# A change to a kernel

A Trainium2 kernel in raw Bass. Each change is traced through the code before it is run; then its result is given, and at the end why.

## The inputs

From the reference program:

~~~python
kernel_name = 'mk_hybrid_d1_jaxref_r8_65fd55'
~~~

The reference program's inputs, by name, type and shape:

~~~text
L0_attn_a_x: float32 [4, 1024, 128]
L0_attn_a_conv_w: float32 [128, 1, 4]
L0_attn_a_conv_b: float32 [128]
L0_attn_a_qk_w: float32 [256, 128]
L0_attn_a_v_w: float32 [256, 128]
L0_attn_a_g_w: float32 [256, 128]
L0_attn_a_g_b: float32 [256]
L0_attn_a_o_w: float32 [128, 256]
L0_attn_a_ln_g: float32 [128]
L0_attn_a_ln_b: float32 [128]
L0_attn_a_freqs: float32 [16, 16]
L0_attn_a_gamma: float32 [16, 1, 1]
L0_attn_b_Wq: float32 [128, 128]
L0_attn_b_Wk: float32 [128, 128]
L0_attn_b_Wv: float32 [128, 128]
L0_attn_b_Wo: float32 [128, 128]
L0_ffn_wqkv: float32 [2, 128, 1536]
L0_ffn_q_scale: float32 [2, 64]
L0_ffn_k_scale: float32 [2, 64]
L0_ffn_wo: float32 [2, 512, 128]
L0_ffn_ln_g: float32 [2, 128]
L0_ffn_ln_b: float32 [2, 128]
L0_ffn_w1: float32 [2, 128, 682]
L0_ffn_b1: float32 [2, 682]
L0_ffn_w2: float32 [2, 341, 128]
L0_ffn_b2: float32 [2, 128]
~~~

## The kernel

This version passes the check below. Parts that the changes do not touch are left out, as marked.

~~~python
import math
from contextlib import ExitStack
import concourse.bass as bass
from concourse import mybir
P = 128
NB, T = 4, 1024
NT = T // P
PAD = 4
EPS = 1e-5
F32 = mybir.dt.float32
F32R = mybir.dt.float32r
BF16 = mybir.dt.bfloat16
ALU = mybir.AluOpType
ACT = mybir.ActivationFunctionType
AX_X = mybir.AxisListType.X
DEPTH = 2
NH, DH = 8, 64
INNER = NH * DH
NPAIR = NH // 2
WIN = 64
WK = P + WIN
HID_DIM = P * 4 * 2 // 3
NHC = 3
HC = -(-HID_DIM // NHC)
QUAD = 4
NQ = NH // QUAD
NSTEP = NB * NQ
LAG = 3
PR = 4
CT = 2
TABLES = 1 + 10 * CT + 1
BH, BD = 16, 8
BG = 4
NG = NB * BH // BG
PARTS = 2
TERMS = PARTS * PARTS * BD
NPAR, NPR = 2, 2
HROWS = P // NPAR
OFFSETS = HROWS - PARTS
VCOLS = 32
RING = 3
MAX_TILES = (4, 7, 6, 5, 3, 2, 1, 0)
MAX_SPLIT = 4
TURN_SLOT = 5
# ... lines 45 to 50 stand in the diff
        self.sem, self.per, self.credit = sem, per, credit
    def at(self, g, k):
        return g * self.per + (self.credit + k)
def allocators(nc, ctx, prefix):
    def sb(name, shape, dt=F32):
        return ctx.enter_context(nc.sbuf_tensor(prefix + name, shape, dt))
    def ps(name, shape, dt=F32):
        return ctx.enter_context(nc.psum_tensor(prefix + name, shape, dt))
    def sem(name):
        return nc.alloc_semaphore(prefix + name)
    return sb, ps, sem
class Norm:
    def __init__(self, sem, keep, chunks, banks, dst, rs, sq):
        self.keep, self.chunks, self.banks = keep, chunks, banks
        self.dst, self.rs, self.sq = dst, rs, sq
        self.s_centred = sem("n_centred")
        self.s_squared = sem("n_squared")
        self.s_copied = sem("n_copied")
        self.s_var = sem("n_var")
        self.s_ln = sem("n_ln")
        self.s_rstd = sem("n_rstd")
        self.s_out = sem("n_out")
    def tensor(self, pe, source, ready=None):
        for c in range(self.chunks + 1):
            if c < self.chunks:
                if ready:
                    ready(pe, c)
                if c >= 2:
                    pe.wait_ge(self.s_copied, c - 1)
                pe.matmul(self.banks[c % 2][:, :], self.keep["centre"][:, :], source(c),
                          start=True, stop=True).then_inc(self.s_centred, 1)
            if c >= 1:
                v = c - 1
                pe.wait_ge(self.s_squared, v + 1)
                if v >= 2:
                    pe.wait_ge(self.s_ln, v - 1)
                pe.matmul(self.banks[2 + v % 2][:, :], self.keep["mean"][:, :], self.sq[:, v % 2, :],
                          start=True, stop=True).then_inc(self.s_var, 1)
    def scalar(self, act):
        for c in range(self.chunks + 1):
            if c < self.chunks:
                act.wait_ge(self.s_copied, c + 1)
                if c >= 2:
                    act.wait_ge(self.s_var, c - 1)
                act.activation(self.sq[:, c % 2, :], self.dst(c), ACT.Square).then_inc(self.s_squared, 1)
            if c >= 1:
                v = c - 1
                act.wait_ge(self.s_var, v + 1)
                act.activation(self.rs(v), self.banks[2 + v % 2][:, :], ACT.Ln,
                               bias=self.keep["eps"][:, :]).then_inc(self.s_ln, 1)
        for c in range(self.chunks):
            act.wait_ge(self.s_ln, self.chunks)
            act.activation(self.rs(c), self.rs(c), ACT.Exp, scale=-0.5).then_inc(self.s_rstd, 1)
    def vector(self, dve):
        for c in range(self.chunks):
            dve.wait_ge(self.s_centred, c + 1)
            dve.tensor_copy(self.dst(c), self.banks[c % 2][:, :]).then_inc(self.s_copied, 1)
        for c in range(self.chunks):
            dve.wait_ge(self.s_squared, self.chunks)
            dve.wait_ge(self.s_rstd, c + 1)
            dve.tensor_tensor(self.dst(c), self.dst(c), self.rs(c), ALU.mult).then_inc(self.s_out, 1)
def half_columns(buffer, pad=0):
    return lambda c: buffer[:, c // 2, pad + c % 2 * 512:pad + (c % 2 + 1) * 512]
def ffn_stage(nc, d, keep, stage):
    X, ident, identb = keep["X"], keep["ident"], keep["identb"]
    with nc.cleanup_on_exit(), ExitStack() as ctx:
        sb, ps, sem = allocators(nc, ctx, f"ffn{stage}_")
        Y = sb("Y", [P, NB, PAD + T])
        U = sb("U", [P, 2, NB, 1 + P])
        Wqkv = sb("Wqkv", [P, DEPTH, 3, INNER])
        Wo = sb("Wo", [P, DEPTH, NPAIR, P])
        W1 = sb("W1", [P, DEPTH, 2, NHC, HC])
        W2 = sb("W2", [HC, DEPTH, NHC, P])
        B1 = sb("B1", [HC, DEPTH, 2, NHC])
        COLS = sb("COLS", [P, DEPTH, 3])
        QS = sb("QS", [P, DEPTH, 2, DH])
        rope = sb("rope", [P, DEPTH, 2, NT, 2, DH])
        masks = sb("masks", [P, 2, 2, P], BF16)
        H1 = sb("H1", [P, 2, NB, P])
        SQ = sb("SQ", [P, 2, NH, DH])
# ... lines 131 to 144 left out
        PT = sb("PT", [P, 2, NPAIR, P])
# ... lines 146 to 161 left out
        scores, negmax, probs, rden, normed = (
            sem(n) for n in ("scores", "negmax", "probs", "rden", "normed"))
# ... lines 164 to 176 left out
        def mlp_at(i, phase):
# ... lines 178 to 181 left out
            at, lag = ahead[phase]
            if phase == "w2" and g - lag == LAST - 1:
                at = 2
            return g - lag if k == at and 0 <= g - lag < DEPTH * NT else None
# ... lines 186 to 207 left out
        def _(sp):
# ... lines 209 to 246 left out
            sp.dma_start(COLS[:, :, :], d["columns"].rearrange("a p n -> p a n")).then_inc(s_mlp_w, 16)
# ... lines 248 to 262 left out
        def _(pe):
            xt = X[:, :].rearrange("p (b t) -> p b t", b=NB)
            def norm_centre(t):
# ... lines 266 to 268 left out
                elif t >= 2:
# ... lines 270 to 272 left out
            def norm_mean(t):
# ... lines 274 to 276 left out
                elif t >= 2:
                    pe.wait_ge(n_ln, t - 1)
                pe.matmul(mean_bank(t), keep["mean"][:, :], nsq[t % 2][:, :], start=True, stop=True).then_inc(n_var, 1)
            def fold_bias():
                pe.wait_ge(s_mlp_w, 16 * 3)
                pe.wait_ge(n_ln, EARLY)
                for l in range(DEPTH):
                    for h in range(2):
                        for j in range(NHC):
                            at = (l * 2 + h) * NHC + j
                            last = pe.matmul(m_ps[0:HC, 0, at:at + 1], W1[:, l, h, j, :], COLS[:, l, 1:2],
# ... lines 288 to 323 left out
            def score(x):
# ... lines 325 to 346 left out
                last.then_inc(scores, 1)
# ... lines 348 to 381 left out
            for i in STEPS:
# ... lines 383 to 433 left out
                if g is not None:
# ... lines 435 to 443 left out
                    elif g >= 1:
# ... lines 445 to 477 left out
        def _(act):
# ... lines 479 to 496 left out
            def exps(x, e):
# ... lines 498 to 520 left out
            for i in STEPS:
# ... lines 522 to 567 left out
                if real(i):
                    exps(i, 0)
                    exps(i, 1)
                if real(i + 1):
                    x = i + 1
                    act.wait_ge(turned, 2 * x + 1)
                    if x >= 2:
                        act.wait_ge(scores, x - 1)
# ... lines 576 to 582 left out
        def _(dve):
# ... lines 584 to 605 left out
            for i in STEPS:
# ... lines 607 to 667 left out
                if real(i):
                    dve.wait_ge(scores, i + 1)
# ... lines 670 to 702 left out
                if real(i + 1):
# ... lines 704 to 706 left out
                    if x >= NB:
                        dve.wait_ge(scores, x - NB + 1)
# ... lines 709 to 755 left out
def attn_a_stage(nc, d, keep):
    X, ident = keep["X"], keep["ident"]
    with nc.cleanup_on_exit(), ExitStack() as ctx:
# ... lines 759 to 849 left out
        def _(pe):
# ... lines 851 to 862 left out
            def gate(n):
                b, c = n // CT, n % CT
                pe.wait_ge(conv, 3 * (b + 1))
                for h in range(2):
                    if c:
                        pe.wait_ge(gated, 2 * (n - 1) + h + 1)
                    elif b:
# ... lines 870 to 899 left out
            def e_product(j):
# ... lines 901 to 904 left out
                elif j == NHALF - 2:
                    pe.wait_ge(q_ready, 2 * NU)
                elif j:
# ... lines 908 to 964 left out
        def _(act):
# ... lines 966 to 1023 left out
            def angle_step(c, i):
# ... lines 1025 to 1027 left out
                elif i == 1:
# ... lines 1029 to 1086 left out
        def _(dve):
# ... lines 1088 to 1099 left out
            at = 1
            for i in range(10):
                n = 1 << i
                for c in range(CT):
                    dve.wait_ge(s_tab, at - c)
                    dve.tensor_scalar(decay[:, c, n:2 * n], decay[:, c, 0:n], gpow[:, i, c:c + 1], None, ALU.mult)\
                       .then_inc(s_tab, 1)
                    at += 1
            dve.wait_ge(s_tab, at)
            dve.tensor_scalar(decay1[:, :, :], decay[:, :, :], 1e-6, None, ALU.add).then_inc(s_tab, 1)
            assert at + 1 == TABLES
# ... lines 1111 to 1214 left out
def attn_b_stage(nc, d, keep):
    X = keep["X"]
    with nc.cleanup_on_exit(), ExitStack() as ctx:
# ... lines 1218 to 1230 left out
        NX = sb("NX", [P, 2, 3, NPAR, NPR, 4])
        NP = sb("NP", [P, 2, PARTS, NPAR * NPR, 2, 4], F32R)
        zeros = sb("zeros", [P, BG, 4])
        MT = sb("MT", [PARTS * BG * NT, 2, P])
        PT = sb("PT", [P, PRING, BG, 512])
# ... lines 1236 to 1240 left out
        qk_dram = nc.dram_tensor("attn_b_qk_parts", (2, PARTS, NB * P, T), F32, kind="Internal").ap()
# ... lines 1242 to 1262 left out
        SETS, LOADS, ROWS, WLOADS = 2 + 2 * NPAR, 2 * NPAR * PARTS, NPAR * PARTS, 3
# ... lines 1264 to 1267 left out
        def max_units(slot):
            i = MAX_TILES[slot]
            if i == 0:
                return [(par, P, [(0, 0, pr) for pr in range(NPR)] + [(4, 1, pr) for pr in range(NPR)])
                        for par in range(NPAR)]
            units = []
            for c in range(1 if i <= 4 else 2):
                packed = (i, c) in ((1, 0), (5, 1))
                width = min(512, (i + 1) * P - c * 512)
                for group in ([range(NPR)] if packed else [[pr] for pr in range(NPR)]):
                    units += [(par, width, [(i, c, pr) for pr in group]) for par in range(NPAR)]
            return units
# ... lines 1280 to 1282 left out
        def width(s):
            return piece(s)[1] - piece(s)[0]
# ... lines 1285 to 1287 left out
        def exp_units(s):
            n = NPR if width(s) <= 256 else 1
            return [(pr, n) for pr in range(0, NPR, n)]
# ... lines 1291 to 1293 left out
        for n in range(-2, NG + 1):
            for slot in range(NT):
                m = max_group(n, slot)
                units = range(0 if m is None else len(max_units(slot)))
# ... lines 1298 to 1303 left out
            for s in range(NPIECE if 0 <= n < NG else 0):
                for u in range(len(exp_units(s))):
# ... lines 1306 to 1311 left out
        diagonals = [s for s in range(NPIECE) if diagonal(s)]
        def last_max(m):
            slot = MAX_SPLIT - 1
            return s1_at[m, slot, len(max_units(slot)) - 1]
        def last_exp(n, s):
            return s2_at[n, s, len(exp_units(s)) - 1]
# ... lines 1318 to 1323 left out
        def first_units():
            return sum(len(max_units(slot)) for slot in range(NT))
# ... lines 1326 to 1329 left out
        def _(sp):
# ... lines 1331 to 1346 left out
            def load(m):
# ... lines 1348 to 1351 left out
                for w, dst in enumerate((QS, KS)):
                    if m and w:
                        sp.wait_ge(s_parts_out[1], 16 * (m // 4 + 1))
                    for par in range(NPAR):
                        lo = (m * NPAR + par) * BD * NPR
                        for a in range(PARTS):
                            at = par * HROWS + a * PARTS * BD
# ... lines 1359 to 1363 left out
                            sp.dma_start(dst[at:at + PARTS * BD, m % RING, :, :].rearrange("p q t -> p (q t)").bitcast(F32),
# ... lines 1365 to 1381 left out
            def rows(m):
                sp.wait_ge(s1_read, s1_at["turn", m] + 1)
                for par in range(NPAR):
                    for a in range(PARTS):
                        at = par * HROWS + OFFSETS + a
                        of = (a * NPAR + par) * NPR * NT
                        sp.dma_start(QS[at:at + 1, m % RING, :, :].rearrange("a q t -> a (q t)").bitcast(F32),
# ... lines 1389 to 1399 left out
            for n in range(NG):
# ... lines 1401 to 1409 left out
                if n + RING < NG:
                    sp.wait_ge(s2_mm, last_exp(n, NPIECE - 1) + 1)
# ... lines 1412 to 1418 left out
        def _(pe):
# ... lines 1420 to 1430 left out
            def product(b, w, i, h):
# ... lines 1432 to 1436 left out
                elif b == 1:
                    pe.wait_ge(turned, 4 * w + 4 + 2 * h + i + 1 if w else 4 + 2 * i + h + 1)
                elif (b, w) == (2, 0):
                    pe.wait_ge(turned, 12 + 2 * h + i + 1)
                elif b:
# ... lines 1442 to 1457 left out
            def projection_piece(k):
                if k < 4:
                    value_product(*divmod(k, 2))
                    return
                b, k = divmod(k - 4, PIECES)
# ... lines 1463 to 1479 left out
            for c in range(4, 8):
                w, h = divmod(c - 4, 2)
# ... lines 1482 to 1487 left out
            def mask(at, par, kind, half, n, first):
                rows = rows_for(par, HROWS)
                pe.matmul(at, causal[rows, kind, half, 0:P],
                          causal[rows, kind, half:half + 1, P:P + HROWS].broadcast_to([HROWS, n, HROWS]), start=first,
                          stop=True, skip_group_check=True)
            def max_unit(m, slot, u):
                k = s1_at[m, slot, u]
                par, width, segments = max_units(slot)[u]
                bank = s1_ps[k % S1_BANKS]
                n = len(segments)
                wait(pe, s1_read, k + 1 - S1_BANKS)
                i, c, _ = segments[0]
                diagonal = c * 512 + width == (i + 1) * P
                if diagonal:
                    at = bank[:, 0:n * width].rearrange("p (q w) -> p q w", q=n)
                    for half in range(2):
                        lo = width - P + half * HROWS
                        mask(at[:, :, lo:lo + HROWS], par, 0, half, n, half == 0)
                rows = rows_for(par, OFFSETS)
                for q, (i, c, pr) in enumerate(segments):
                    last = pe.matmul(bank[:, q * width:(q + 1) * width], QS[rows, m % RING, pr, i * P:(i + 1) * P],
                                     KS[rows, m % RING, pr, c * 512:c * 512 + width], start=not diagonal, stop=True,
                                     skip_group_check=True)
                last.then_inc(s1_mm, 1)
            def turn_unit(m):
                k = s1_at["turn", m]
                pe.wait_ge(s1_read, k + 1 - S1_BANKS)
                pe.wait_ge(parts, PARTS * (m + 1))
                pe.matmul(s1_ps[k % S1_BANKS][0:PARTS * BG * NT, 0:P],
                          NP[:, m % 2, :, :, :, :].rearrange("p a g h i -> p (a g h i)").bitcast(F32),
                          keep["ident"][:, :], start=True, stop=True).then_inc(s1_mm, 1)
            def exp_unit(n, s, u):
                k = s2_at[n, s, u]
                half, j = PIECES_OF[s]
                first, pack = exp_units(s)[u]
                lo, hi = piece(s)
                w = hi - lo
                wait(pe, probs, k - 1)
                if (n, s, u) == (0, 0, 0):
                    pe.wait_ge(held, 4 * (NB - 2))
                if (s, u) == (0, 0):
                    pe.wait_ge(s_rows[n % 2], 16 * ROWS * (n // 2 + 1))
                bank = [s2_ps[k % 2][:, par * 512:par * 512 + pack * w] for par in range(NPAR)]
                masked = n < SELECTS and diagonal(s)
                if masked:
                    for h in range(2):
                        for par in range(NPAR):
                            at = bank[par].rearrange("p (q w) -> p q w", q=pack)[:, :, h * HROWS:(h + 1) * HROWS]
                            mask(at, par, 1, h, pack, h == 0)
                for q in range(pack):
                    for par in range(NPAR):
                        rows = rows_for(par, HROWS)
                        last = pe.matmul(bank[par][:, q * w:(q + 1) * w],
                                         KS[rows, n % RING, first + q, j * P:(j + 1) * P],
                                         QS[rows, n % RING, first + q, lo:hi], start=not masked and q == 0, stop=True,
                                         skip_group_check=True)
                last.then_inc(s2_mm, 1)
            def value_block(n, s):
                half, j = PIECES_OF[s]
                if (n, s) == (0, 0):
                    pe.wait_ge(v_copied, 2 * NB)
                if s == 0:
                    pe.wait_ge(vq, n + 1)
                if j == 0:
                    wait(pe, o_read[1 - half], n + half)
                pe.wait_ge(probs, last_exp(n, s) + 1)
                if n >= SELECTS and diagonal(s):
                    pe.wait_ge(s_masked, len(diagonals) * (n - SELECTS) + diagonals.index(s) + 1)
                lo, hi = piece(s)
                for g in range(BG):
                    last = pe.matmul(o_ps[VCOLS * g:VCOLS * (g + 1), lo - half * 512:512], VQ[:, n % 2, g, j, :],
                                     PT[:, (n * NPIECE + s) % PRING, g, 0:hi - lo], start=(j == 0),
                                     stop=(j == 4 * half + 3), skip_group_check=True)
                last.then_inc(pv, 1)
            def output_unit(b, half):
                k = s1_at["out", b, half]
                wait(pe, s1_read, k + 1 - S1_BANKS)
                pe.wait_ge(s_scaled, 2 * b + half + 1)
                pe.matmul(s1_ps[k % S1_BANKS][:, :], Wo[:, :], OA[:, b % 2, half * 512:(half + 1) * 512],
                          start=True, stop=True).then_inc(s1_mm, 1)
            FIRST = first_units() - NT
            def begin_maxima(m, slot, u):
                if u == 0 and slot == MAX_SPLIT:
# ... lines 1571 to 1593 stand in the diff
                                begin_maxima(m, slot, v)
# ... lines 1595 to 1601 stand in the diff
                        m = max_group(n, slot)
                        if m is not None:
                            begin_maxima(m, slot, v)
                            max_unit(m, slot, v)
                        if (slot, v) == (TURN_SLOT, 0) and n == -1:
                            turn_unit(0)
                        if m == 0 and v:
                            before, first = first, first + 1
                            for k in range((2 * PIECES + 4) * before // FIRST, (2 * PIECES + 4) * first // FIRST):
                                projection_piece(k)
                if n == NG:
                    for s in range(NPIECE - PLAG, NPIECE):
                        value_block(NG - 1, s)
                for b in range(NB):
                    if n == final_step(b):
                        for half in range(2):
                            output_unit(b, half)
                return first
            first = 0
            for n in range(-2, NG + 1):
                first = step(n, first)
        @block.scalar
        def _(act):
            act.preload_act_table_set("natural_log_exp_and_others")
            def square(c):
                act.wait_ge(n_centred, c + 1)
                if c >= 2:
                    act.wait_ge(n_var, c - 1)
                act.activation(n_sq[:, c % 2, :], s1_ps[c % 2][:, :], ACT.Square).then_inc(n_squared, 1)
            def rstd(c):
                act.wait_ge(n_var, c + 1)
                if c >= 2:
                    act.wait_ge(n_out, c - 1)
                act.activation(n_rs[:, c % 2, :], var_ps[c % 2][:, :], ACT.Ln, bias=keep["eps"][:, :]).then_inc(n_ln, 1)
                act.wait_ge(n_ln, c + 1)
                act.activation(n_rs[:, c % 2, :], n_rs[:, c % 2, :], ACT.Exp, scale=-0.5).then_inc(n_rstd, 1)
            def first_part(b, w):
                act.wait_ge(rsum, 2 * b + w + 1)
                wait(act, s_parts_out[w], 16 * b)
                if b == 1:
                    act.wait_ge(s_first_rows, 16 * 2)
                act.activation(RP[:, w, 0, :], work_buffers(b, w)[0], ACT.Copy).then_inc(upper, 1)
            def hold(b, w):
                if b == 2:
                    act.wait_ge(v_mm, 2 * (2 + w))
                else:
                    act.wait_ge(lower, 2 + w + 1)
                for i in range(2):
                    act.wait_ge(ab_mm, 8 * b + 4 * w + 2 * i + 2)
                    act.activation(work_buffers(b, w)[i], s2_ps[i][:, :], ACT.Copy).then_inc(held, 1)
            def copy_values(b):
                for half in range(2):
                    act.wait_ge(v_mm, 2 * b + half + 1)
                    act.activation(VB[:, 4 * b:4 * b + 4, 4 * half:4 * half + 4, :, :]
                                   .rearrange("p g t h e -> p t g (h e)"),
                                   o_ps[:, :].rearrange("p (t g x) -> p t g x", t=4, g=BH // BG), ACT.Copy)\
                       .then_inc(v_copied, 1)
            for c in range(2):
                square(c)
            for c in range(2):
                rstd(c)
            first_part(0, 0)
            for c in range(2, 4):
                square(c)
            rstd(2)
            rstd(3)
            first_part(0, 1)
            for c in range(4, 6):
                square(c)
            for c in range(4, 8):
                if c >= 6:
                    square(c)
                rstd(c)
            first_part(1, 0)
            copy_values(0)
            first_part(1, 1)
            copy_values(1)
            hold(2, 0)
            copy_values(2)
            hold(2, 1)
# ... lines 1682 to 1692 left out
            def copy_out(n, half):
                act.wait_ge(pv, pv_at[n, (3, NPIECE - 1)[half]] + 1)
# ... lines 1695 to 1698 left out
            def exp_unit(n, s, u):
                k = s2_at[n, s, u]
                first, pack = exp_units(s)[u]
                w = width(s)
                at = n * NPIECE + s
                act.wait_ge(s2_mm, k + 1)
                if u == 0 and at >= PRING:
                    act.wait_ge(pv, pv_at[divmod(at - PRING, NPIECE)] + 1)
                bank = s2_ps[k % 2][:, :].rearrange("p (r x) -> p r x", r=NPAR)[:, :, 0:pack * w]
                out = PT[:, at % PRING, NPAR * first:NPAR * (first + pack), 0:w]
                if pack > 1:
                    bank = bank.rearrange("p r (q w) -> p r q w", q=pack)
                    out = out.rearrange("p (q r) w -> p r q w", r=NPAR)
                act.activation(out, bank, ACT.Exp).then_inc(probs, 1)
            for n in range(NG):
                for s in range(NPIECE):
                    for u in range(len(exp_units(s))):
                        exp_unit(n, s, u)
                        if (s, u) == (PLAG - 1, 0) and n >= 1:
# ... lines 1718 to 1726 left out
                        if (s, u) == (3 + PLAG, 0):
# ... lines 1728 to 1737 left out
        def _(dve):
# ... lines 1739 to 1767 left out
            for c in range(4, NCH):
                w, h = divmod(c - 4, 2)
# ... lines 1770 to 1772 left out
            def max_unit(m, slot, u):
                k = s1_at[m, slot, u]
                par, width, segments = max_units(slot)[u]
# ... lines 1776 to 1780 left out
                bank = s1_ps[k % S1_BANKS][:, 0:n * width]
                if i == 0:
                    at, bank = NX[:, m % 2, 0:3:2, par, :, 0], bank.rearrange("p (c q w) -> p c q w", c=2, q=NPR)
                else:
                    at = NX[:, m % 2, 2 if c else i // 4, par, pr:pr + n, i % 4]
                    bank = bank.rearrange("p (q w) -> p q w", q=n)
                dve.tensor_reduce(at, bank, AX_X, ALU.max, negate=True).then_inc(s1_read, 1)
# ... lines 1788 to 1808 left out
            for n in range(-2, NG + 1):
                closing = [b for b in range(NB - 1) if n == final_step(b)]
                for slot in range(NT):
                    m = max_group(n, slot)
                    scores = range(0 if m is None else len(max_units(slot)))
                    for u in scores[:1]:
# ... lines 1815 to 1817 left out
                    for u in scores[1:]:
# ... lines 1819 to 1833 left out
        def _(pool):
            pool.memset(zeros[:, :, :], 0.0).then_inc(s_set, 1)
            for par in range(NPAR):
                at = par * HROWS + TERMS
                pool.wait_ge(s_set, 2 * par + 1)
                pool.memset(KS[at:(par + 1) * HROWS, :, :, :].bitcast(F32), 1.0).then_inc(s_set, 1)
                pool.wait_ge(s_set, 2 * par + 2)
                pool.memset(QS[at:par * HROWS + OFFSETS, :, :, :].bitcast(F32), 0.0).then_inc(s_set, 1)
# ... lines 1842 to 1848 left out
            def turn_and_add(b, w):
                k = 4 * (b - 2) + 2 * w
                a, c = work_buffers(b, w)
                for i, at in enumerate((a, c)):
                    pool.wait_ge(held, k + i + 1)
                    pool.tensor_tensor(at, at, rope[:, 2 * w + i, :], ALU.mult).then_inc(rotated, 1)
# ... lines 1855 to 1864 left out
            def values(m):
                pool.wait_ge(v_copied, 2 * (m // 4 + 1))
                if m >= 2:
                    pool.wait_ge(pv, pv_at[m - 2, NPIECE - 1] + 1)
# ... lines 1869 to 1887 left out
            def select_future(n, s):
                pool.wait_ge(probs, last_exp(n, s) + 1)
                at = PT[:, (n * NPIECE + s) % PRING, :, 0:P]
                pool.affine_select(at, at, [[0, BG], [1, P]], ALU.is_ge, 0.0, base=0, channel_multiplier=-1)\
# ... lines 1892 to 1910 left out
def output_stage(nc, out, keep):
    X, ident = keep["X"], keep["ident"]
    with nc.cleanup_on_exit(), ExitStack() as ctx:
# ... lines 1914 to 1920 left out
        def _(pe):
            for n in range(N):
                if n >= 4:
                    pe.wait_ge(s_copied, n - 3)
                for i in range(4):
                    at = (4 * n + i) * P
                    last = pe.transpose(bank[n % 4][:, i * P:(i + 1) * P], X[:, at:at + P], ident[:, :])
# ... lines 1928 to 2003 left out
def kernel(**inputs):
# ... lines 2005 to 2012 left out
    by_row = np.arange(P).reshape(NG // NB, NPR, NPAR, BD).transpose(0, 2, 3, 1).reshape(P)
# ... lines 2014 to 2059 left out
    for name, value in arrays.items():
        feeds[f"in_{name}_dram"] = np.ascontiguousarray(value)
        d[name] = nc.dram_tensor(f"in_{name}_dram", value.shape, mybir.dt.from_np(value.dtype),
                                 kind="ExternalInput").ap()
    out = nc.dram_tensor("out_0_dram", (NB, T, P), F32, kind="ExternalOutput").ap()
    network(nc, d, out)
    return run_bass_kernel_spmd(nc, [feeds], core_ids=[0]).results[0]["out_0_dram"]
~~~

## The check

Each version is built for the chip and then run in the instruction-level simulator with its race detector on. The run must end, and the outputs must be finite and agree with the reference within bounds. A version can fail by a data race, a semaphore race, a deadlock, NaN or inf, wrong values, a read of memory that it has not written, or a refusal by the build. The simulator fills memory that was never written with NaN and refuses most reads of bytes that still belong to an earlier tile.

## Change 1, to the kernel above

~~~diff
--- before.py
+++ after.py
@@ -45,6 +45,7 @@
 PIECES_OF = [(0, j) for j in range(4)] + [(1, j) for j in range(8)]
 NPIECE = len(PIECES_OF)
 PRING, PLAG = 4, 2
+ORDER = ("essesv", "evsess", "esvss", "ev", "esessv", "esvsses", "esvsses", "essvsse", "essvse", "essvsse", "esssvss", "esv")
 S1_BANKS = 3
 class Count:
     def __init__(self, sem, per, credit=0):
@@ -1571,23 +1572,19 @@
                     if m == 0:
                         pe.wait_ge(s_set, SETS)
                     pe.wait_ge(s_load[m % RING], 16 * LOADS * (m // RING + 1))
-            def score_columns(slot, u):
-                return max_units(slot)[u][1] * len(max_units(slot)[u][2])
-            def exp_columns(s, u):
-                return NPAR * width(s) * exp_units(s)[u][1]
-            ALL_SCORES = sum(score_columns(slot, u) for slot in range(NT) for u in range(len(max_units(slot))))
-            ALL_EXPS = sum(exp_columns(s, u) for s in range(NPIECE) for u in range(len(exp_units(s))))
             def step(n, first):
                 scores = [(slot, u) for slot in range(NT) for u in range(len(max_units(slot)))]
-                done = columns = exps = 0
+                done = 0
                 for s in range(NPIECE if 0 <= n < NG else 0):
-                    at = n * NPIECE + s - PLAG
-                    if at >= 0:
-                        value_block(*divmod(at, NPIECE))
-                    for u in range(len(exp_units(s))):
-                        exp_unit(n, s, u)
-                        exps += exp_columns(s, u)
-                        while done < len(scores) and columns * ALL_EXPS < exps * ALL_SCORES:
+                    u = 0
+                    for kind in ORDER[s]:
+                        if kind == "e":
+                            exp_unit(n, s, u)
+                            u += 1
+                        elif kind == "v":
+                            if n * NPIECE + s >= PLAG:
+                                value_block(*divmod(n * NPIECE + s - PLAG, NPIECE))
+                        else:
                             slot, v = scores[done]
                             m = max_group(n, slot)
                             if m is not None:
@@ -1595,7 +1592,6 @@
                                 max_unit(m, slot, v)
                             if (slot, v) == (TURN_SLOT, 0) and n + 1 < NG:
                                 turn_unit(n + 1)
-                            columns += score_columns(slot, v)
                             done += 1
                 if n < 0:
                     for slot, v in scores:
~~~

### Trace

1. The hunks, in order.
- Hunk 1 adds the constant `ORDER`, twelve strings of `e`, `s` and `v`, indexed by piece number.
- Hunk 2 removes `score_columns`, `exp_columns`, `ALL_SCORES`, `ALL_EXPS` and the column-balance `while`. For 0 <= n < NG the PE issues now follow `ORDER[s]`. This touches the order of `exp_unit` (banks `s2_ps`, semaphore `s2_mm`), `value_block` (`o_ps`, `pv`) and `max_unit`/`turn_unit` (`s1_ps`, `s1_mm`).
- Hunk 3 removes the `columns` counter. No tile, semaphore or operand is new.

2. Does `ORDER` have one string per piece? `PIECES_OF` holds 4 + 8 = 12 pairs, so `NPIECE` is 12. The strings are essesv, evsess, esvss, ev, esessv, esvsses, esvsses, essvsse, essvse, essvsse, esssvss, esv, which is 12. Indexing is in range.

3. Do the `e` counts match `len(exp_units(s))`? `exp_units` gives 2 units when the width exceeds 256, else 1. The body of `piece` is left out; the bank use `lo - half * 512:512` and the causal pieces suggest widths 512, 384, 256, 128 for half 0, and 512 five times, 384, 256, 128 for half 1. That gives 2, 2, 1, 1, 2, 2, 2, 2, 2, 2, 1, 1. The strings have e counts 2, 2, 1, 1, 2, 2, 2, 2, 2, 2, 1, 1. These agree, so `s2_mm` and `probs` keep their totals.

4. Is `v` issued once per piece, and does moving it after an `e` close a cycle? Each string holds exactly one `v`. At n=0, s=0 and s=1 the test `n * NPIECE + s >= PLAG` skips it; at s=2 it calls `value_block(0, 0)`. At NG the unchanged tail issues the last two blocks.
- `exp_unit` on ScalarE waits for `pv` of piece `at - PRING`, four pieces back. At piece `at`, PE has issued values through `at - 3` before the first `e`, which covers `at - 4`.
- The ScalarE unit for `at` therefore never needs a value block that sits behind it. The PE wait `probs >= k - 1` concerns the unit two back, whose ScalarE work needs only older value blocks. This closes.

5. How many score units does a step owe? The list is `scores = [(slot, u) ...]` over all eight slots, with `MAX_TILES = (4, 7, 6, 5, 3, 2, 1, 0)`.
- i=4: one column block, not packed, 2 groups x 2 parities = 4.
- i=7: two blocks, 4 + 4 = 8.
- i=6: 4 + 4 = 8.
- i=5: c=0 gives 4, c=1 is packed and gives 2, so 6.
- i=3: 4. i=2: 4.
- i=1: packed, 2.
- i=0: one unit per parity, 2, each also carrying segment (4, 1, pr).
The total is 4 + 8 + 8 + 6 + 4 + 4 + 2 + 2 = 38.

6. How many `s` does `ORDER` hold? Per string:
- essesv 3, evsess 3, esvss 3, ev 0: sum 9.
- esessv 3, esvsses 4, esvsses 4, essvsse 4: sum 24.
- essvse 3, essvsse 4, esssvss 5, esv 1: sum 37.
So `done` ends at 37, and `scores[37]`, which is (slot 7, u=1), is never visited for any n from 0 to 15. The old `while` ran until `columns` reached `ALL_SCORES`, because at the last exp unit `exps == ALL_EXPS`; it issued all 38.

7. Does anything else issue the missing unit? The only other loop over scores is under `if n < 0`. The `n == NG` tail issues value blocks, and `output_unit` follows. Nothing flushes the remainder.

8. Do the consumers drop it too? VectorE runs `scores = range(0 if m is None else len(max_units(slot)))` and then `scores[:1]` and `scores[1:]`, so it still takes both units of slot 7. The index table `s1_at` is built over `range(0 if m is None else len(max_units(slot)))`, so it still gives the missing unit a number K. Its counted wait is in left-out lines, but the PE side pairs `k = s1_at[...]`, bank `k % S1_BANKS`, and one `s1_mm` increment per numbered unit with one `s1_read` increment per VectorE reduction.

9. What happens after the first omission, at the end of n=0? The increments of `s1_mm` total K when VectorE needs K + 1 for unit K. The next PE unit, K + 1, needs `s1_read >= K + 2 - 3 = K - 1`, which holds, so it runs and raises `s1_mm` to K + 1. VectorE then reduces bank `K % 3`, which still holds unit K - 3. A wrong maximum enters `NX`, and VectorE now runs one count late. No PE write overtakes that read, since unit K + 3 waits for `s1_read >= K + 1`; a race is not the result here.

10. How does the lag grow? Each step whose slot 7 has a group adds one. With r units missing, before PE unit k issues, `s1_mm` is k - r, so VectorE can have finished at most k - r units. PE needs k + 1 - 3 = k - 2.
- r=1: k - 1 >= k - 2, passes.
- r=2: k - 2 >= k - 2, passes with no slack.
- r=3: k - 3 < k - 2, and PE waits for VectorE while VectorE waits for PE.
Steps n = 0, 1, 2 give r = 3, so the first score unit of n=3 stalls. `max_group`'s body is left out, but 16 groups run over n from -2 to 16, so many full slot-7 visits fall at n >= 0.

11. Could another failure stop the run sooner? The early wrong maxima only shift the exponent, and stale finite scores sit in written columns: the unit three earlier, slot 6 u=0, fills 2 x 256 columns. Even with fewer omissions, VectorE's last waits would exceed the final `s1_mm`. `turn_unit` moves with its slot (5, 0) and is still issued once in each step from n = 0 to 14, where `n + 1 < NG`.

12. Forecast: the e and v placements hold, while the s total is 37 against 38. The shortfall is certain on every schedule and ends in PE and VectorE waiting on each other over `s1_read` and `s1_mm`. Wrong maxima come earlier but are only visible in outputs that the run never delivers. A deadlock is expected.

Verdict before the run: it deadlocks (chance of passing: 3 in 100).

### Result

The version deadlocked.

~~~text
DeadlockException: Deadlock detected!
simulate(): machine quiescent with 59 timeline(s) still parked — deadlock:
  core 0 I-11319: parked on SemWait { wait: SyncWait { sync_type: semaphore, id: 141, ant_name: Some("attn_b_o_read1"), wait_mode: sem_ge_imm, wait_value: Some(3), wait_reg: None }, receive_overhead_ns: 0 }
  core 0 I-13062: parked on SemWait { wait: SyncWait { sync_type: semaphore, id: 133, ant_name: Some("attn_b_s1_read"), wait_mode: sem_ge_imm, wait_value: Some(166), wait_reg: None }, receive_overhead_ns: 29 }
  core 0 I-16676: parked on SemWait { wait: SyncWait { sync_type: semaphore, id: 136, ant_name: Some("attn_b_s2_mm"), wai
~~~

## Trying a fix

Step 10 found it. The wait on `attn_b_s1_read` for 166 is `k + 1 - S1_BANKS` at k = 168, likely the first score of n = 3 after three omissions. `ORDER` must supply a thirty-eighth `s`; ending the last string with it leaves every other position alone.

~~~diff
--- before.py
+++ after.py
@@ -46,5 +46,5 @@
 NPIECE = len(PIECES_OF)
 PRING, PLAG = 4, 2
-ORDER = ("essesv", "evsess", "esvss", "ev", "esessv", "esvsses", "esvsses", "essvsse", "essvse", "essvsse", "esssvss", "esv")
+ORDER = ("essesv", "evsess", "esvss", "ev", "esessv", "esvsses", "esvsses", "essvsse", "essvse", "essvsse", "esssvss", "esvs")
 S1_BANKS = 3
 class Count:
~~~

With 38 `s`, `done` reaches `len(scores)` in every step from 0 to 15, and `scores[37]` supplies the missing `s1_mm` increment without an index past the list. The unit still follows its piece's exponent unit and value block, as before the change. The remaining risk is a second wait cycle in left-out lines, since scores now run behind their old places relative to the exponents. That risk looks small, so a pass is expected. Chance of passing: 91 in 100.

The patched version passed the check.

The run confirms that one more `s` completes the schedule and that the values agree; the patched version was not run on a chip. The patch cures the fault and adds no wait. It keeps the hand-written `ORDER` and gives up no part of the change. The place of the added letter is one choice among several, and the run does not rank them. That k = 168 is the first score of n = 3 rests on left-out lines: the body of `max_group` and the numbering of `s1_at`. No other printed place needs mending.

## Why change 1 failed

The rule comes from the code: every score unit numbered in `s1_at` must raise `s1_mm` once on the PE and `s1_read` once on VectorE. Before the change the `while` guaranteed this, since `exps` reached `ALL_EXPS` at the last exponent unit of a step and `columns` then had to reach `ALL_SCORES`.

A chip would hang on the same unsatisfied waits; the Trainium skill's page on debugging hangs lists unsatisfiable semaphore waits as a cause.

The trace in hindsight. The forecast was right. Steps 5 and 6 decided it by setting 38 score units against 37 letters; step 10 then placed the stall at "the first score unit of n=3", which the printed wait value supports. Step 3 took the piece widths from a left-out body, and the patched version, with the same `e` counts per string, bears the counts out. Step 8 inferred VectorE's wait from left-out lines, and step 10 lacked `max_group`; the printed wait fits both. The stale maxima of steps 9 and 11 stay unobserved, since no output was delivered.

To carry over. When a computed issue loop is replaced by a hand-written schedule, count each kind of entry against the list its consumer still walks, and follow a shortfall through the ring of banks to the step where the slack runs out.
